# A change to a kernel

A Trainium2 kernel in raw Bass. Each change is traced through the code before it is run; then its result is given, and at the end why.

## The inputs

From the reference program:

~~~python
kernel_name = 'mk_decoder_postln_d1_seqx_r4_5d1401'
~~~

The reference program's inputs, by name, type and shape:

~~~text
x: float32 [32, 112, 256]
ctx_1024: float32 [32, 375, 256]
L0_attn_Wq: float32 [256, 256]
L0_attn_bq: float32 [256]
L0_attn_Wk: float32 [256, 256]
L0_attn_bk: float32 [256]
L0_attn_Wv: float32 [256, 256]
L0_attn_bv: float32 [256]
L0_attn_Wo: float32 [256, 256]
L0_attn_bo: float32 [256]
L0_xattn_in_proj_weight: float32 [768, 256]
L0_xattn_in_proj_bias: float32 [768]
L0_xattn_out_proj_weight: float32 [256, 256]
L0_xattn_out_proj_bias: float32 [256]
L0_xattn_lambda_q1: float32 [8]
L0_xattn_lambda_k1: float32 [8]
L0_xattn_lambda_q2: float32 [8]
L0_xattn_lambda_k2: float32 [8]
L0_ffn_gate_w: float32 [8, 256]
L0_ffn_w1: float32 [8, 1024, 256]
L0_ffn_w2: float32 [8, 256, 1024]
L0_ffn_w3: float32 [8, 1024, 256]
~~~

## The kernel

This version passes the check below. Parts that the changes do not touch are left out, as marked.

~~~python
from contextlib import ExitStack
import concourse.bass as bass
from concourse import mybir
F32 = mybir.dt.float32
F16 = mybir.dt.float16
I32 = mybir.dt.int32
ACT = mybir.ActivationFunctionType
ALU = mybir.AluOpType
AX = mybir.AxisListType
B, T, D = 32, 112, 256
S, SC = 375, 125
H, DH = 16, 16
KD = D // 128
NT = B * T
EXP, FF = 8, 1024
# ... lines 16 to 18 left out
VROW = H * VW
TERMS = 3
STACK = TERMS * 32
PAIRS = H // 2
WSCALE = 64.0
WCOLS = 2 * KD * FF + FF // 128 * D
CUTS = B // EXP
CUT = WCOLS // CUTS
class Phase:
    def __init__(self, nc, ctx, name):
        self.nc, self.ctx, self.name, self.semaphores = nc, ctx, name, []
        ctx.callback(self.close)
# ... lines 31 to 33 left out
    def sb(self, name, shape, dt):
        return self.ctx.enter_context(self.nc.sbuf_tensor(f"{self.name}_{name}", shape, dt))
    def ps(self, name, shape, dt=F32):
        return self.ctx.enter_context(self.nc.psum_tensor(f"{self.name}_{name}", shape, dt))
    def sem(self, name):
        self.semaphores.append(self.nc.alloc_semaphore(f"{self.name}_{name}"))
        return self.semaphores[-1]
    def sems(self, name, n):
        return [self.sem(f"{name}{i}") for i in range(n)]
# ... lines 43 to 54 left out
    def count(self, per, lag=0, off=None):
# ... lines 56 to 60 left out
def wait_alone(eng, sem, value, holds):
    eng.wait_ge(*holds)
    wait(eng, sem, value)
def wait(eng, sem, value):
    if not isinstance(value, int) or value > 0:
        eng.wait_ge(sem, value)
def pipeline(eng, body, count, unroll, first, lead, lag):
    for c in range(-lead, count + lag):
# ... lines 69 to 74 stand in the diff
V_TILES = 4
PX_GROUPS_AT = ((0, 1), (2, 3), (4, 5), (6, 7))
PC_GROUPS_AT = ((0,), (1,), (2, 3), (4, 5))
def groups_before(n):
    u, r = divmod(n, 4)
    return 26 * u + (8 + 6 * (r - 1) if r else 0)
def turned_before(n):
    u, r = divmod(n, 4)
    return 10 * u + (4 + 2 * (r - 1) if r else 0)
def halves_stored(n):
    if n < 0:
        return 0
    u, r = divmod(n, 4)
    return (96 * u + (64 if r == 0 else 96)) if r % 2 == 0 else (64 * u + (32 if r == 1 else 64))
def values_stored(n):
    u, r = divmod(n, 4)
    return 16 * (u + (1 if r == 2 else 0)) if r % 2 == 0 else 16 * (2 * u + (1 if r == 1 else 2))
# ... lines 92 to 104 stand in the diff
    parts = 4
    step_at = {"turn": (1, -4), "row0": (1, 1), "heads": (2, -2), "query": (2, -4), "out0": (3, -1), "proj": (3, -2)}
    names = list(step_at)
    on = lambda b: 0 <= b < B
    is_px = lambda n: n % 4 == 0
    with ExitStack() as ctx:
        ph = Phase(nc, ctx, "front")
        w = ph.sb("w", [128, 6, KD, D], F32)
        w_hi = ph.sb("w_hi", [128, 6, KD, D], F16)
        w_lo = ph.sb("w_lo", [128, 6, KD, D], F16)
# ... lines 115 to 119 left out
        src = ph.sb("src", [128, 2, KD, PC_W], F32)
        src_hi = ph.sb("src_hi", [128, 2, KD, PC_W], F16)
        src_lo = ph.sb("src_lo", [128, 2, KD, PC_W], F16)
        t_hi = ph.sb("t_hi", [128, 2, 4, PC_W], F16)
        t_lo = ph.sb("t_lo", [128, 2, 4, PC_W], F16)
        v = ph.sb("v", [SC, 2, V_TILES, VROW], F32)
        val = ph.sb("val", [T, 2, CHUNK, VROW + 16], F32)
        kst = ph.sb("kst", [STACK + 1, 2, PAIRS, PX_W], F16)
        qst = ph.sb("qst", [STACK + 1, 2, 2, PAIRS, PX_W], F16)
        mx = ph.sb("mx", [T, nb, H], F32)
        neg_mx = ph.sb("neg_mx", [H, nb, T], F16)
# ... lines 131 to 143 left out
        y_hi = ph.sb("y_hi", [128, nb, KD, T], F16)
        y_lo = ph.sb("y_lo", [128, nb, KD, T], F16)
        q_hi = ph.sb("q_hi", [128, nb, KD, T], F16)
        q_lo = ph.sb("q_lo", [128, nb, KD, T], F16)
        bank_max = ph.ps("bank_max", [128, 512])
        bank_score = [ph.ps(f"bank_score{i}", [128, 512]) for i in range(2)]
# ... lines 150 to 153 left out
        w_hi_ready, w_ready, consts_loaded, ident_ready, zeros_ready, ones_ready = (ph.sem(s) for s in (
            "w_hi_ready", "w_ready", "consts_loaded", "ident_ready", "zeros_ready", "ones_ready"))
        early_zeros, early_ones, early_loaded = (ph.sem(s) for s in ("early_zeros", "early_ones", "early_loaded"))
        src_loaded, halves_out, values_out = ph.sems("src_loaded", 2), ph.sems("halves_out", 2), ph.sems("values_out", 2)
        src_hi_ready, src_ready, group_full, t_hi_ready, group_read = (ph.sem(s) for s in (
            "src_hi_ready", "src_ready", "group_full", "t_hi_ready", "group_read"))
        stack_loaded = ph.sems("stack_loaded", 2)
        row_loaded, x_loaded, x_stored, side_stored = (ph.sems(s, nb) for s in (
            "row_loaded", "x_loaded", "x_stored", "side_stored"))
        max_full, max_read, scores_full, probs_ready, probs_used, out_read = (ph.sem(s) for s in (
            "max_full", "max_read", "scores_full", "probs_ready", "probs_used", "out_read"))
        full = {n: ph.sem(f"full_{n}") for n in names}
        read = {n: ph.sem(f"read_{n}") for n in names}
        recip_ready, stats_ready, mv_ready, x_bias_ready, small_ready, y_ready, y_hi_ready, q_hi_ready = (
            ph.sem(s) for s in ("recip_ready", "stats_ready", "mv_ready", "x_bias_ready", "small_ready", "y_ready",
# ... lines 169 to 174 left out
        v_out = cross_v.rearrange("(c j p) n -> p c j n", j=V_TILES, p=SC)
# ... lines 176 to 181 left out
        with nc.Block() as block:
            @block.sync
            def _(sp):
                def load_src(n):
# ... lines 186 to 188 left out
                    where = px_src[:, :, bass.ts(n // 4, PX_W)] if is_px(n) else pc_src[:, :, bass.ts(pc_item(n), PC_W)]
                    sp.dma_start(src[:, n % 2, :, 0:width(n)], where).then_inc(src_loaded[n % 2], 16)
# ... lines 191 to 208 left out
                def store_turned(n, i):
                    s = n % 2
                    wait(sp, group_read, groups_before(n) + KD * (i + 1))
                    for half, tile in enumerate((t_hi, t_lo)):
                        if is_px(n):
                            where = (stack_q, stack_k)[i][n // 4, half].rearrange("(m p) n -> p m n", p=128)
                        else:
                            where = cross_k[half].rearrange("(m p) n -> p m n", p=128)[:, :, bass.ts(pc_item(n), PC_W)]
# ... lines 217 to 221 left out
                def load_stacks(n):
# ... lines 223 to 227 left out
                    wait(sp, scores_full, parts * (4 * u - 4))
                    for term, half in enumerate((0, 1, 0)):
                        sp.dma_start(kst[32 * term:32 * term + 32, s],
                                     stack_q[u, half].rearrange("(q g) n -> q g n", g=PAIRS)).then_inc(stack_loaded[s], 16)
                    for term, half in enumerate((0, 0, 1)):
                        for i in range(2):
                            row = 32 * term + 16 * i
                            sp.dma_start(qst[row:row + 16, s, i],
                                         stack_k[u, half].rearrange("(q g) n -> q g n", g=PAIRS)[16 * i:16 * i + 16]
                                         ).then_inc(stack_loaded[s], 16)
                for c in range(-4, B + 4):
# ... lines 239 to 241 left out
                    if on(c + 3):
                        b = c + 3
                        wait(sp, x_bias_ready, b - nb + 1)
                        sp.dma_start(x_in[:, b % nb], a["x"][bass.ts(b, T), :]).then_inc(x_loaded[b % nb], 16)
                    load_stacks(n - 1)
                    if on(c + 1):
                        b = c + 1
                        at = slice((b % CHUNK) * T, (b % CHUNK + 1) * T)
                        wait(sp, read["row0"], b + 1)
                        sp.dma_start(qst[STACK:STACK + 1, (b // CHUNK) % 2, :, :, at].rearrange("o u g t -> o (u g) t"),
                                     neg_mx[:, b % nb]).then_inc(row_loaded[b % nb], 16)
                    if 0 <= n < ITEMS:
                        store_turned(n, 0)
                    if on(c - 3):
                        b = c - 3
                        wait(sp, y_ready, b + 1)
                        sp.dma_start(x1[bass.ts(b, T), 0:D], y[:, b % nb]).then_inc(x_stored[b % nb], 16)
                    if on(c - 4):
                        b = c - 4
                        wait(sp, read["query"], b + 1)
                        for half, tile in enumerate((q_hi, q_lo)):
                            sp.dma_start(cross_q[half].rearrange("(m p) n -> p m n", p=128)[:, :, bass.ts(b, T)],
                                         tile[:, b % nb]).then_inc(side_stored[b % nb], 16)
                    if 0 <= n < ITEMS and is_px(n):
                        store_turned(n, 1)
                    if c == B:
                        for p in range(2):
# ... lines 269 to 274 stand in the diff
                    sp.wait_ge(halves_out[p], halves_stored(ITEMS - 2 + p))
                    sp.wait_ge(values_out[p], values_stored(ITEMS - 2 + p))
                for p in range(nb):
# ... lines 278 to 284 stand in the diff
                    if not 0 <= n < ITEMS:
                        return
                    s, cols = n % 2, slice(0, width(n))
                    wait(pool, src_loaded[s], 16 * (n // 2 + 1))
                    wait(pool, group_full, groups_before(n - 1) if n else 0)
                    pool.tensor_copy(src_hi[:, s, :, cols], src[:, s, :, cols]).then_inc(src_hi_ready, 1)
                    wait(pool, src_hi_ready, n + 1)
                    pool.tensor_tensor(src_lo[:, s, :, cols], src[:, s, :, cols], src_hi[:, s, :, cols],
# ... lines 293 to 297 left out
                pool.memset(kst[STACK:STACK + 1], 1.0).then_inc(ones_ready, 1)
                pool.wait_ge(ones_ready, 3)
                for i, constant in enumerate((-0.5, EPS, -1.0)):
                    pool.memset(power[:, i:i + 1], constant).then_inc(ident_ready, 1)
                pool.memset(ident[:], 0.0).then_inc(ident_ready, 1)
                pool.wait_ge(ident_ready, 4)
# ... lines 304 to 310 stand in the diff
                    if on(c):
                        p = c % nb
                        wait(pool, x_loaded[p], 16 * (c // nb + 1))
                        wait(pool, read["proj"], c - nb + 1)
                        pool.tensor_tensor(x_bias[:, p], x_in[:, p], b_out[:], ALU.add).then_inc(x_bias_ready, 1)
                    if on(c - 3):
# ... lines 317 to 328 left out
            def _(act):
# ... lines 330 to 341 left out
                for c in range(-4, B + 4):
                    n = c + 4
                    for e in range(parts):
                        if e == 1 and on(c - 1):
                            b = c - 1
                            wait(act, probs_used, parts * (b + 1))
                            wait(act, full["out0"], b - 1)
                            nc.scalar.activation(outs[:, b % 2], bank_out[:, 0:4 * T], ACT.Copy).then_inc(out_read, 1)
                        if on(c):
                            k = parts * c + e
                            wait(act, scores_full, k + 1)
                            wait(act, probs_used, k - 3)
                            nc.scalar.activation(probs[:, k % 4], bank_score[e % 2][0:T, 0:4 * T], ACT.Exp,
                                                 scale=SELF_SCALE).then_inc(probs_ready, 1)
# ... lines 356 to 369 left out
                        if e == 1 and on(c + 1):
                            b = c + 1
                            wait(act, full["row0"], b + 1)
                            wait(act, row_loaded[b % nb], 16 * (b // nb))
                            nc.scalar.activation(neg_mx[:, b % nb], bank_of("row0")[0:H, 0:T], ACT.Copy, scale=-1.0).then_inc(read["row0"], 1)
# ... lines 375 to 391 left out
            def _(dve):
                nc.vector.memset(qst[:], 0.0).then_inc(zeros_ready, 1)
                nc.vector.memset(cqst[:], 0.0).then_inc(early_zeros, 1)
# ... lines 395 to 399 left out
                def evacuate(n, j):
# ... lines 401 to 413 left out
                    if is_px(n):
                        u = n // 4
                        wait(dve, probs_used, parts * (4 * u - 4))
                        rows, out, i = T, val[:, u % 2, tile, 0:VROW], 0
                    else:
                        wait(dve, values_out[s], values_stored(n) - 16)
                        rows, out, i = SC, v[:, s, tile], 1
                    nc.vector.tensor_tensor(out.rearrange("p (h w) -> p h w", w=VW)[:, :, 0:DH],
                                            bank[0:rows, 0:D].rearrange("p (h w) -> p h w", w=DH),
                                            bias_v[0:rows, i].rearrange("p (h w) -> p h w", w=DH), ALU.add).then_inc(group_read, 1)
                for c in range(-4, B + 4):
                    n = c + 4
                    for e in range(parts):
                        if e == 1 and on(c - 3):
                            wait(dve, stats_ready, c - 2)
                        if on(c + lead):
                            b = c + lead
                            wait(dve, max_full, parts * b + e + 1)
                            nc.vector.tensor_reduce(mx[:, b % nb].rearrange("p (u g) -> p u g", u=2)[:, :, 2 * e:2 * e + 2],
                                                    bank_max[0:T, 0:4 * T].rearrange("p (u g t) -> p u g t", u=2, t=T),
                                                    AX.X, ALU.max).then_inc(max_read, 1)
# ... lines 435 to 472 left out
            def _(pe):
                pe.wait_ge(ident_ready, 5)
                def project(n, j):
# ... lines 476 to 488 left out
                    for at, (kd, wt, xt) in enumerate(terms):
# ... lines 490 to 493 left out
                        else:
                            rows = T if is_px(n) else SC
                            at_row = (j - turned) * rows
                            last = nc.tensor.matmul(bank[0:rows, 0:D], xt[:, s, kd, at_row:at_row + rows], wt[:, i, kd, :], **flags)
                    last.then_inc(group_full, 1)
                def scores(b, e):
                    s, cols = (b // CHUNK) % 2, slice((b % CHUNK) * T, (b % CHUNK + 1) * T)
                    if e == 0:
                        wait(pe, row_loaded[b % nb], 16 * (b // nb + 1))
                    wait(pe, probs_ready, parts * b + e - 1)
                    for at in range(2):
                        g = 2 * e + at
                        last = nc.tensor.matmul(bank_score[e % 2][0:T, at * 2 * T:(at + 1) * 2 * T], kst[:, s, g, cols],
                                                qst[:, s, :, g, cols], start=True, stop=True)
                    last.then_inc(scores_full, 1)
                def maxima(b, e):
                    s, cols = (b // CHUNK) % 2, slice((b % CHUNK) * T, (b % CHUNK + 1) * T)
                    if e == 0:
                        wait(pe, stack_loaded[s], 144 * (b // CHUNK // 2 + 1))
                    wait(pe, max_read, parts * b + e)
                    for u in range(2):
                        for at in range(2):
                            g = 2 * e + at
                            last = nc.tensor.matmul(bank_max[0:T, (2 * u + at) * T:(2 * u + at + 1) * T],
                                                    qst[0:STACK, s, u, g, cols], kst[0:STACK, s, g, cols], start=True, stop=True)
                    last.then_inc(max_full, 1)
                def weigh(b, e):
                    u, tile = divmod(b, CHUNK)
# ... lines 522 to 525 left out
                    wait(pe, probs_ready, k + 1)
# ... lines 527 to 530 left out
                    last.then_inc(probs_used, 1)
                def step(c, name):
# ... lines 533 to 540 left out
                    if name == "row0":
                        wait(pe, max_read, parts * (b + 1))
                        last = nc.tensor.transpose(bank[0:H, 0:T], mx[:, p], ident[0:T, 0:T])
                    elif name == "out0":
# ... lines 545 to 547 left out
                    elif name == "heads":
# ... lines 549 to 551 left out
                    elif name == "proj":
# ... lines 553 to 555 left out
                    elif name == "turn":
# ... lines 557 to 559 left out
                    elif name == "query":
# ... lines 561 to 567 left out
                for c in range(-4, B + 4):
# ... lines 569 to 572 left out
                    for e in range(parts):
                        todo = groups_at(n, e)
                        if on(c):
                            scores(c, e)
                        if on(c + lead):
                            maxima(c + lead, e)
# ... lines 579 to 588 left out
ROW = D + 4
CAP = NT + 256
BLOCK = 256
BT = BLOCK // 128
BLOCKS = (2 * NT + EXP * (BLOCK - 1)) // BLOCK
FC = FF // 128
DUMMY = EXP * CAP
# ... lines 596 to 598 left out
UNITS = 2 * H
GROUPS, CHUNKS = UNITS // 4, S // SC
PARTS = GROUPS * CHUNKS
CROSS_SCALE = 1.0 / (DH // 2) ** 0.5
STEP_AT = {"score": (0, -2), "row1": (3, 0), "out1": (7, -1), "heads": (11, -1), "proj": (13, -1),
           "row0": (15, 1), "out0": (18, 0), "turn": (22, -1)}
READ_AT = {"score": (1, -2), "row1": (4, 0), "out1": (8, -1), "heads": (12, -1), "proj": (14, -1),
# ... lines 606 to 618 left out
    for n, (lo, hi) in enumerate(ROUTE_GROUPS):
        start = lo + 2 * (c - hi - 2)
        if c >= hi + 2 and start < hi:
            return n, range(start, min(start + 2, hi))
    return None, ()
def cross(nc, a, cross_k, cross_q, cross_v, x1, w_halves, routed, rows, table_i, table_f, w, kst, qst):
    nb = CROSS_RING
# ... lines 626 to 632 stand in the diff
        w_out = ph.sb("w_out", [128, KD, D], F32)
        b_out = ph.sb("b_out", [T, D], F32)
        val = ph.sb("val", [SC, nb, CHUNKS * VROW + 16], F32)
        mx = ph.sb("mx", [T, nb, UNITS], F32)
        neg_mx = ph.sb("neg_mx", [16, nb, 2, T], F16)
        probs = ph.sb("probs", [SC, PROBS, 4 * T], F32)
        outs = ph.sb("outs", [128, 2, 4 * T], F32)
# ... lines 640 to 654 left out
        ew_half = ph.sb("ew_half", [128, 2, CUT], F16)
        y_t = ph.sb("y_t", [128, nb, KD, T], F32)
        score = ph.sb("score", [T, B, EXP], F32)
# ... lines 658 to 662 left out
        both = ph.sb("both", [T, B, EXP], F16)
        slot_i = ph.sb("slot_i", [T, 2, B], I32)
# ... lines 665 to 668 left out
        earlier = ph.sb("earlier", [T, T], F16)
        ones = ph.sb("ones", [T, 128], F16)
# ... lines 671 to 679 left out
        tb = {n: ph.sb(n, [128, BLOCKS], F32) for n in ("first", "used", "off", "off2", "row", "wexp")}
# ... lines 681 to 685 left out
        coef = ph.sb("coef", [T, 8, 2], F32)
        bank_max = [ph.ps(f"bank_max{i}", [128, 2, 512]) for i in range(2)]
        bank_score = [ph.ps(f"bank_score{i}", [128, 512]) for i in range(2)]
        bank_out = ph.ps("bank_out", [128, 512])
        bank = ph.ps("bank_step", [128, 512])
        consts_loaded, consts_ready, ident_ready, stacks_ready, lam_ready, lam_prod_ready = (ph.sem(s) for s in (
# ... lines 692 to 699 stand in the diff
        recip_ready, weight_ready, heads_ready, stats_ready, mv_ready, x_bias_ready, small_ready, y_ready = (
            ph.sem(s) for s in ("recip_ready", "weight_ready", "heads_ready", "stats_ready", "mv_ready",
                                "x_bias_ready", "small_ready", "y_ready"))
        ew_loaded, ew_stored, ew_big_ready, ew_hi_ready, ew_ready = (ph.sem(s) for s in (
            "ew_loaded", "ew_stored", "ew_big_ready", "ew_hi_ready", "ew_ready"))
        route_consts, route_ops, gap_ready, ex_ready, both_ready, rank_full, rank_read, slots_ready, scattered = (
            ph.sem(s) for s in ("route_consts", "route_ops", "gap_ready", "ex_ready", "both_ready", "rank_full", "rank_read",
                                "slots_ready", "scattered"))
        table_ops, pad_ready, padding_ready, padded, w_first = (ph.sem(s) for s in (
            "table_ops", "pad_ready", "padding_ready", "padded", "w_first"))
# ... lines 710 to 716 stand in the diff
            @block.sync
            def _(sp):
                sp.dma_start(w_out[:], a["xo_t"].rearrange("(k p) n -> p k n", p=128)).then_inc(consts_loaded, 16)
                sp.dma_start(b_out[:], a["xbo"][None, :].to_broadcast([T, D])).then_inc(consts_loaded, 16)
                sp.dma_start(gate_w[:], a["gate_t"].rearrange("(k p) n -> p k n", p=128)).then_inc(consts_loaded, 16)
                for i in range(4):
                    sp.dma_start(lam_in[:, i], a[f"lambda{i}"][None, :].to_broadcast([T, DH // 2])).then_inc(consts_loaded, 16)
                sp.wait_ge(stacks_ready, 1)
                def load(b):
                    p = b % nb
                    wait(sp, scores_full, PARTS * (b - nb + 1))
                    wait(sp, probs_used, PARTS * (b - nb + 1))
                    if b >= 2:
                        load_cross(sp, b, cross_k, cross_q, kst, qst, loaded[p])
                    sp.dma_start(val[:, p, 0:CHUNKS * VROW].rearrange("p (c n) -> p c n", c=CHUNKS),
                                 cross_v.rearrange("(b c p) n -> p b c n", c=CHUNKS, p=SC)[:, b]).then_inc(val_loaded[p], 16)
                    wait(sp, x_bias_ready, b - nb + 1)
                    sp.dma_start(x_in[:, p], x1[bass.ts(b, T), :]).then_inc(x_loaded[p], 16)
# ... lines 735 to 742 stand in the diff
                    if on(c + lead + 1):
                        load(c + lead + 1)
                    if on(c + 1):
                        row(c + 1, 0)
                    if c == B:
                        wait(sp, ew_stored, 16 * CUTS)
# ... lines 749 to 752 left out
                for e in range(EXP):
                    at = sp.value_load(pad_row[0:1, e:e + 1], min_val=0, max_val=DUMMY - BLOCK)
                    sp.dma_start(routed[bass.ds(at, BLOCK), :].rearrange("(p j) n -> p j n", j=BT), pad[:]).then_inc(padded, 16)
# ... lines 756 to 759 left out
            def _(pool):
                pool.dma_start(ew[:], a["experts"][0]).then_inc(ew_loaded, 16)
                pool.memset(val[:, :, CHUNKS * VROW:], 0.0).then_inc(stacks_ready, 1)
# ... lines 763 to 775 left out
                pool.iota(rows[:, :, D:D + 1], pattern=[[T, B], [0, 1]], base=0, channel_multiplier=1, **small_numbers).then_inc(route_consts, 1)
# ... lines 777 to 789 left out
                def scatter(n, b):
                    wait(pool, slots_ready, n + 1)
                    for k in range(2):
                        pool.indirect_dma_start(routed[:, :], bass.IndirectOffsetOnAxis(ap=slot_i[:, k, b:b + 1], axis=0),
                                                rows[:, b, :], None).then_inc(scattered, 16)
                def split_weights(b):
                    wait(pool, ew_loaded, 16 * (b + 1))
                    wait(pool, ew_stored, 16 * b)
                    for i in range(pieces):
                        cols = slice(i * piece, (i + 1) * piece)
# ... lines 800 to 832 left out
                pool.wait_ge(ew_stored, 16 * B)
                pool.wait_ge(scattered, 32 * B)
            @block.scalar
            def _(act):
# ... lines 837 to 839 left out
                def half_out(b, h):
                    wait(act, probs_used, PARTS * b + (h + 1) * PARTS // 2)
                    wait(act, full[f"out{h}"], b)
                    nc.scalar.activation(outs[:, h], bank_out[:, 0:4 * T], ACT.Copy).then_inc(out_read[h], 1)
                def step_read(b, name):
                    p = b % nb
# ... lines 846 to 852 stand in the diff
                        nc.scalar.activation(heads_t[:, p], bank[:, 0:KD * T].rearrange("p (k t) -> p k t", k=KD),
                                             ACT.Copy).then_inc(read[name], 1)
                    elif name == "turn":
                        wait(act, full["score"], b - nb + 1)
                        nc.scalar.activation(y_t[:, p], bank[:, 0:KD * T].rearrange("p (k t) -> p k t", k=KD),
                                             ACT.Copy).then_inc(read[name], 1)
                    elif name == "score":
                        nc.scalar.activation(score[:, b], bank[0:T, 0:EXP], ACT.Copy).then_inc(read[name], 1)
                for c in range(first, last):
                    for e in range(PARTS):
                        if on(c):
                            n = PARTS * c + e
                            wait(act, scores_full, n + 1)
                            wait(act, probs_used, n + 1 - PROBS)
                            nc.scalar.activation(probs[:, e % PROBS], bank_score[e % 2][0:SC, 0:4 * T], ACT.Exp,
                                                 scale=CROSS_SCALE).then_inc(probs_ready, 1)
# ... lines 869 to 871 left out
                        if e == NORMALISE_AT and on(c - 1):
# ... lines 873 to 875 left out
                            nc.scalar.activation(rows[:, b, 0:D], r[:, p], ACT.Identity, scale=small[:, p, 1:2],
                                                 bias=small[:, p, 3:4]).then_inc(y_ready, 1)
                        for name in ("row1", "heads", "row0", "turn", "score"):
# ... lines 879 to 888 left out
            def _(dve):
# ... lines 890 to 905 left out
                def normalise(b, h):
                    p = b % nb
                    name = f"out{h}"
                    us = slice(16 * h, 16 * h + 16)
# ... lines 910 to 926 left out
                def route(n, at):
# ... lines 928 to 930 left out
                    s = score[:, lo:hi]
# ... lines 932 to 935 left out
                    if at == 2:
                        wait(dve, read["score"], hi)
# ... lines 938 to 940 left out
                    elif at == 3:
# ... lines 942 to 944 left out
                    elif at == 4:
                        after(3)
                        tt(pick[:, 0:size], equal[:, 0:size], of_expert(prio[:]), ALU.mult).then_inc(route_ops, 1)
                    elif at == 5:
                        after(4)
                        reduce(top[:, 0:size], pick[:, 0:size], AX.X, ALU.max).then_inc(route_ops, 1)
                    elif at == 6:
                        after(5)
                        tt(onehot[:, 0, 0:size], pick[:, 0:size], of_batch(top[:, 0:size]), ALU.is_equal).then_inc(route_ops, 1)
                    elif at == 7:
# ... lines 955 to 957 left out
                    elif at == 8:
                        after(7)
                        reduce(best[:, 1, 0:size], second[:, 0:size], AX.X, ALU.max).then_inc(route_ops, 1)
                    elif at == 9:
# ... lines 962 to 964 left out
                    elif at == 10:
                        after(9)
                        tt(pick[:, 0:size], equal[:, 0:size], of_expert(prio[:]), ALU.mult).then_inc(route_ops, 1)
                    elif at == 11:
                        after(10)
                        reduce(top[:, 0:size], pick[:, 0:size], AX.X, ALU.max).then_inc(route_ops, 1)
                    elif at == 12:
                        after(11)
                        tt(onehot[:, 1, 0:size], pick[:, 0:size], of_batch(top[:, 0:size]), ALU.is_equal).then_inc(route_ops, 1)
                    elif at == 13:
                        after(12)
                        tt(both[:, lo:hi], onehot[:, 0, 0:size], onehot[:, 1, 0:size], ALU.add).then_inc(both_ready, 1)
                    elif at == 14:
                        nc.vector.scalar_tensor_tensor(out=absv[:, 0:size], in0=s, scalar=-1.0, in1=s,
                                                       op0=ALU.mult, op1=ALU.max).then_inc(route_ops, 1)
                    elif at == 15:
# ... lines 981 to 983 left out
                    elif at == 16:
# ... lines 985 to 988 left out
                    elif at == 17:
# ... lines 990 to 992 left out
                    elif at == 18:
                        after(17)
                        reduce(den[:, :, 0:size], picked[:, :, 0:size], AX.X, ALU.add).then_inc(route_ops, 1)
                    elif at == 19:
                        after(18)
                        for i in range(2):
                            nc.vector.reciprocal(rows[:, lo:hi, D + 2 + i], den[:, i, 0:size]).then_inc(route_ops, 1)
                    elif at == 20:
                        tt(named[:, 0:size], onehot[:, 0, 0:size], of_expert(expert[:]), ALU.mult).then_inc(route_ops, 1)
                    elif at == 21:
                        after(21)
                        reduce(rows[:, lo:hi, D + 1], named[:, 0:size], AX.X, ALU.add).then_inc(route_ops, 1)
                    elif at == PARTS + 5:
# ... lines 1006 to 1009 left out
                    elif at == PARTS + 6:
# ... lines 1011 to 1014 left out
                    elif at == PARTS + 7:
                        after(25)
                        reduce(slot[:, :, 0:size], pos[:, :, 0:size], AX.X, ALU.add).then_inc(route_ops, 1)
                    elif at == PARTS + 8:
                        after(26)
                        nc.vector.tensor_copy(slot_i[:, :, lo:hi], slot[:, :, 0:size]).then_inc(slots_ready, 1)
                for c in range(first, last):
                    for e in range(PARTS):
                        g, k = divmod(e, CHUNKS)
                        if e == AGGREGATE_AT and on(c - 1):
                            wait(dve, stats_ready, c)
                        if k != 1 and on(c + lead):
# ... lines 1027 to 1033 stand in the diff
                            nc.vector.bn_aggr(mv[:, p], stats[:, p]).then_inc(mv_ready, 1)
                        for h in range(2):
                            at, lag = READ_AT[f"out{h}"]
                            if at == e and on(c + lag):
                                normalise(c + lag, h)
                        if e == READ_AT["proj"][0] and on(c - 1):
                            b = c - 1
# ... lines 1041 to 1051 left out
                        if n is not None:
                            route(n, PARTS + e)
# ... lines 1054 to 1075 left out
                then(tt(tb["off2"][:], tb["off"][:], tb["used"][:], ALU.mult))
                then(v.scalar_tensor_tensor(out=tb["row"][:], in0=table_f[:, 0], scalar=float(CAP), in1=tb["off2"][:],
                                            op0=ALU.mult, op1=ALU.add))
                then(v.tensor_scalar(tb["wexp"][:], table_f[:, 0], float(EXP - 1), float(CUTS), ALU.min, ALU.mult))
                v.tensor_scalar(table_f[:, 1], block_no[:], float(BLOCK), None, ALU.mult)
                then(v.tensor_copy(table_i[:, 0], tb["row"][:]))
                then(v.tensor_copy(table_i[:, 1], tb["wexp"][:]))
# ... lines 1083 to 1108 stand in the diff
                    if g == 0:
                        wait(pe, val_loaded[p], 16 * (b // nb + 1))
                    if at == 0:
                        wait(pe, out_read[1 - h], b + h)
                    for k in range(CHUNKS):
                        e = g * CHUNKS + k
                        wait(pe, probs_ready, PARTS * b + e + 1)
                        for i in range(4):
                            col = k * VROW + (2 * g + i // 2) * VW
                            last = nc.tensor.matmul(bank_out[32 * i:32 * i + 32, at * T:(at + 1) * T],
                                                    val[:, p, col:col + 32], probs[:, e % PROBS, i * T:(i + 1) * T],
                                                    start=k == 0, stop=k == CHUNKS - 1)
                        last.then_inc(probs_used, 1)
                def step(c, name):
# ... lines 1123 to 1131 left out
                    if name in ("row0", "row1"):
                        h = int(name[-1])
                        wait(pe, max_read, 2 * GROUPS * b + GROUPS * (h + 1))
                        last = nc.tensor.transpose(bank[0:16, 0:T], mx[:, p, 16 * h:16 * h + 16], ident[0:T, 0:T])
                    elif name in ("out0", "out1"):
# ... lines 1137 to 1143 left out
                    elif name == "heads":
# ... lines 1145 to 1147 left out
                    elif name == "proj":
# ... lines 1149 to 1153 left out
                    elif name == "turn":
                        wait(pe, y_ready, b + 1)
                        for k in range(KD):
                            last = nc.tensor.transpose(bank[:, k * T:(k + 1) * T], rows[:, b, 128 * k:128 * k + 128], ident[0:T, 0:T])
                    elif name == "score":
# ... lines 1159 to 1162 left out
                def rank(n):
# ... lines 1164 to 1167 left out
                    wait(pe, read["row1"], min(hi + 3, B))
                    wait(pe, read["score"], min(hi + 1, B))
                    wait(pe, both_ready, n + 1)
                    flat = both[:, lo:hi].rearrange("p b e -> p (b e)")
                    nc.tensor.matmul(bank[0:T, 0:size * EXP], earlier[:], flat, start=True, stop=size == 1)
                    for back in range(1, size):
                        nc.tensor.matmul(bank[0:T, back * EXP:size * EXP], ones[:, 0:T], both[:, lo:hi - back].rearrange("p b e -> p (b e)"),
                                         start=False, stop=back == size - 1)
                    for i in range(size):
                        last = nc.tensor.matmul(bank[:, 256:256 + EXP], ones[:], both[:, lo + i], start=i == 0, stop=i == size - 1)
                    last.then_inc(rank_full, 1)
# ... lines 1179 to 1188 stand in the diff
                                weigh(b, before)
                        for name, (at, lag) in STEP_AT.items():
                            if at == e and on(c + lag):
                                step(c, name)
                        n = ended_group(c - 2)
                        if e == RANK_AT and n is not None:
                            rank(n)
def experts(nc, routed, weights, w, table_i, table_f, y_out):
    with ExitStack() as ctx:
        ph = Phase(nc, ctx, "experts")
        rows = ph.sb("rows", [128, 2, BT, ROW], F32)
        x_hi = ph.sb("x_hi", [128, 2, KD, BLOCK], F16)
        x_lo = ph.sb("x_lo", [128, 2, KD, BLOCK], F16)
        gated = ph.sb("gated", [128, 2, BLOCK], F32)
        hid = ph.sb("hid", [128, 2, BLOCK], F32)
        h_hi = ph.sb("h_hi", [128, 2, FC, BLOCK], F16)
        h_lo = ph.sb("h_lo", [128, 2, FC, BLOCK], F16)
# ... lines 1206 to 1218 left out
        ident_ready = ph.sem("ident_ready")
        w_loaded, rows_loaded, y_stored = ph.sems("w_loaded", 2), ph.sems("rows_loaded", 2), ph.sems("y_stored", 2)
        x_turned, x_hi_ready, x_ready, h_full, gated_ready, hid_ready, h_hi_ready, h_ready, y_full, y_ready = (
            ph.sem(n) for n in ("x_turned", "x_hi_ready", "x_ready", "h_full", "gated_ready", "hid_ready",
                                "h_hi_ready", "h_ready", "y_full", "y_ready"))
        meta, meta2, meta_done = (ph.sem(n) for n in ("meta", "meta2", "meta_done"))
        def cols(p, half, col, n):
            return w[:, p, col // CUT, half, col % CUT:col % CUT + n]
        w13 = lambda p, half, mat, k, f: cols(p, half, (mat * KD + k) * FF + f * 128, 128)
        w2 = lambda p, half, f: cols(p, half, 2 * KD * FF + f * D, D)
        with nc.Block() as block:
            @block.sync
            def _(sp):
                def body(s):
# ... lines 1233 to 1235 left out
                    row = sp.value_load(table_i[0:1, 0, bass.ds(j, 1)], min_val=0, max_val=DUMMY)
                    expert = sp.value_load(table_i[0:1, 1, bass.ds(j, 1)], min_val=0, max_val=CUTS * (EXP - 1))
                    wait(sp, x_turned, s.count(1, -1))
                    wait_alone(sp, meta_done, s.count(1, -1), (ident_ready, 2))
                    sp.dma_start(rows[:, p], routed[bass.ds(row, BLOCK), :].rearrange("(i p) n -> p i n", p=128)).then_inc(rows_loaded[p], 16)
# ... lines 1241 to 1243 left out
                    sp.dma_start(w[:, p].rearrange("p q h n -> p q (h n)"), weights[bass.ds(expert, CUTS)].rearrange("q p h n -> p q (h n)")).then_inc(w_loaded[p], 16)
                pipeline(sp, body, BLOCKS, 2, 3, 1, 0)
            @block.gpsimd
            def _(pool):
# ... lines 1248 to 1251 left out
                def body(s):
# ... lines 1253 to 1256 left out
                    for i in range(BT):
                        wait(pool, y_ready, s.count(BT, 0, i + 1))
                        pool.indirect_dma_start(y_out[:, :], bass.IndirectOffsetOnAxis(ap=dest_i[:, p, i:i + 1], axis=0),
# ... lines 1260 to 1264 left out
            def _(act):
# ... lines 1266 to 1275 left out
                def body(s):
# ... lines 1277 to 1293 left out
                    elif s.live(1):
# ... lines 1295 to 1297 left out
            def _(dve):
# ... lines 1299 to 1308 left out
                def destinations(s):
                    p, j = s.slot(), s.item()
                    col = lambda c: rows[:, p, :, D + c]
                    wait(dve, rows_loaded[p], s.uses() * 16)
                    wait(dve, y_stored[p], (s.uses() - 1) * (16 * BT))
                    nc.vector.tensor_tensor(first[:, p], col(1), table_f[:, 0, bass.ds(j, 1)].to_broadcast([128, BT]), ALU.is_equal).then_inc(meta, 1)
# ... lines 1315 to 1321 left out
                    nc.vector.scalar_tensor_tensor(out=spare[:, p], in0=col(1), scalar=0.0,
                                                   in1=table_f[:, 1, bass.ds(j, 1)].to_broadcast([128, BT]),
# ... lines 1324 to 1329 left out
                def body(s):
# ... lines 1331 to 1343 left out
                    elif s.live(1):
# ... lines 1345 to 1347 left out
            def _(pe):
                pe.wait_ge(ident_ready, 2)
                def turn(s):
# ... lines 1351 to 1353 left out
                    for k in range(KD):
                        for i in range(BT):
                            last = nc.tensor.transpose(bank_x[:, k * BLOCK + i * 128:k * BLOCK + i * 128 + 128],
                                                       rows[:, p, i, k * 128:(k + 1) * 128], ident[:])
                    last.then_inc(x_turned, 1)
                def body(s):
# ... lines 1360 to 1376 left out
                    for f in range(FC):
                        wait(pe, h_ready, s.count(FC, 0, f + 1))
                        for i in range(BT):
                            if f == 0:
                                wait(pe, y_ready, s.count(BT, -1, i + 1))
                            for n, (ht, wh) in enumerate(((h_hi, 0), (h_hi, 1), (h_lo, 0))):
                                end = f == FC - 1 and n == TERMS - 1
# ... lines 1384 to 1388 left out
def finish(nc, rows, y_in, out):
    chunks = 4
    n = B // chunks
    with ExitStack() as ctx:
        ph = Phase(nc, ctx, "finish")
# ... lines 1394 to 1402 left out
        stored, consts_ready, half_sum, sum_ready, stats_ready, mv_ready, small, out_ready = (
            ph.sem(s) for s in ("stored", "consts_ready", "half_sum", "sum_ready", "stats_ready", "mv_ready",
                                "small", "out_ready"))
        batches = lambda a: a.rearrange("(c i t) n -> c t i n", c=chunks, i=n)
        x = rows[:, :, 0:D].rearrange("t (c i) n -> t c i n", c=chunks)
# ... lines 1408 to 1456 left out
def decoder(nc, a):
    dram = lambda name, shape, dt: nc.dram_tensor(name, shape, dt)
    with ExitStack() as ctx:
        stack_q = dram("stack_q", [B // CHUNK, 2, D, PX_W], F16)
        stack_k = dram("stack_k", [B // CHUNK, 2, D, PX_W], F16)
        cross_q = dram("cross_q", [2, D, NT], F16)
        cross_k = dram("cross_k", [2, D, B * S], F16)
        cross_v = dram("cross_v", [B * S, VROW], F32)
        x1 = dram("x1", [NT, D], F32)
# ... lines 1466 to 1473 stand in the diff
        rows = ctx.enter_context(nc.sbuf_tensor("rows", [T, B, ROW], F32))
        w = ctx.enter_context(nc.sbuf_tensor("w", [128, 2, CUTS, 2, CUT], F16))
        cross(nc, a, cross_k, cross_q, cross_v, x1, w_halves, routed, rows, table_i, table_f, w, ckst, cqst)
        experts(nc, routed, w_halves, w, table_i, table_f, y)
        finish(nc, rows, y, a["out"])
def kernel(x, ctx_1024, L0_attn_Wq, L0_attn_bq, L0_attn_Wk, L0_attn_bk, L0_attn_Wv, L0_attn_bv, L0_attn_Wo, L0_attn_bo,
# ... lines 1480 to 1487 left out
    def units(a):
        lead = a.shape[:-1]
        return np.moveaxis(a.reshape(*lead, PAIRS, 2, DH), -3, -1).reshape(*lead, D)
# ... lines 1491 to 1495 left out
    arrays = {
        "x": x,
        "x_t": x.T,
        "ctx_t": np.asarray(ctx_1024).reshape(B * S, D).T,
# ... lines 1500 to 1519 left out
    return got.reshape(B, T, D)
~~~

## The check

Each version is built for the chip and then run in the instruction-level simulator with its race detector on. The run must end, and the outputs must be finite and agree with the reference within bounds. A version can fail by a data race, a semaphore race, a deadlock, NaN or inf, wrong values, a read of memory that it has not written, or a refusal by the build. The simulator fills memory that was never written with NaN and refuses most reads of bytes that still belong to an earlier tile. The race detector takes semaphore waits and drains, with what follows from them, as order. Queue order serves between TensorE's matmuls and transposes, except in the row-tile case below; on another engine it does not order a compute instruction's write after an earlier compute instruction's read, whatever the distance. It also counts as data races, when nothing orders them, two engines on one PSUM bank and 32-partition quadrant, reads included; two matmuls from different row tiles of one tiling mode into one bank and quadrant; and two Pool instructions in which different Q7 cores both read or both write the same 16 partitions, the cores being counted from each operand's start partition. A wait on an engine's compute instruction covers its earlier compute instructions. Most reads of SBUF or PSUM bytes last written under another tensor's name are refused, padding included.

## Change 1, to the kernel above

~~~diff
--- before.py
+++ after.py
@@ -69,6 +69,7 @@
         body(Step(None, c, unroll, count))
 SELF_SCALE = 1.0 / D ** 0.5
 CROSS_RING = 3
+TILE_ROWS = 16 * TERMS
 CHUNK = 4
 PX_W, PC_W = CHUNK * T, 500
 ITEMS = B
@@ -92,13 +93,15 @@
 def load_cross(sp, b, cross_k, cross_q, kst, qst, sem):
     p = b % CROSS_RING
     for term, half in enumerate((0, 1, 0)):
-        sp.dma_start(kst[32 * term:32 * term + 32, p],
-                     cross_k[half].rearrange("(g r) n -> r g n", r=32)[:, :, bass.ts(b, S)]).then_inc(sem, 16)
+        src = cross_k[half].rearrange("(g j r) n -> j r g n", j=2, r=16)
+        for j in range(2):
+            row = 64 * j + 16 * term
+            sp.dma_start(kst[row:row + 16, p], src[j, :, :, bass.ts(b, S)]).then_inc(sem, 16)
     for term, half in enumerate((0, 0, 1)):
         src = cross_q[half].rearrange("(g i r) n -> i r g n", i=4, r=8)
         for i in range(4):
-            row = 32 * term + 8 * i
-            sp.dma_start(qst[row:row + 8, p, :, i * T:(i + 1) * T], src[i, :, :, bass.ts(b, T)]).then_inc(sem, 16)
+            row = 64 * (i // 2) + 16 * term + 8 * (i % 2)
+            sp.dma_start(qst[row:row + 8, p, :, (i % 2) * T:(i % 2 + 1) * T], src[i, :, :, bass.ts(b, T)]).then_inc(sem, 16)
 def front(nc, a, stack_q, stack_k, cross_q, cross_k, cross_v, x1, ckst, cqst):
     nb = 4
     lead = 2
@@ -269,6 +272,7 @@
                             wait(sp, halves_out[p], halves_stored(ITEMS - 2 + p))
                             wait(sp, side_stored[p], 32)
                         wait(sp, early_zeros, 1)
+                        wait(sp, early_ones, 1)
                         for b in range(2):
                             load_cross(sp, b, cross_k, cross_q, ckst, cqst, early_loaded)
                 for p in range(2):
@@ -278,7 +282,7 @@
                     uses = (B - 1 - p) // nb + 1
                     sp.wait_ge(x_stored[p], 16 * uses)
                     sp.wait_ge(side_stored[p], 32 * uses)
-                sp.wait_ge(early_loaded, 16 * 30)
+                sp.wait_ge(early_loaded, 2 * 16 * 6 * TERMS)
             @block.gpsimd
             def _(pool):
                 def split_src(n):
@@ -304,7 +308,7 @@
                 pool.affine_select(out=ident[:], in_=ident[:], compare_op=ALU.not_equal, fill=1.0, base=0,
                                    pattern=[[-1, 128]], channel_multiplier=1).then_inc(ident_ready, 1)
                 pool.wait_ge(ident_ready, 5)
-                pool.memset(ckst[STACK:STACK + 1], 1.0).then_inc(early_ones, 1)
+                pool.memset(ckst[:], 1.0).then_inc(early_ones, 1)
                 pool.wait_ge(early_ones, 1)
                 pool.wait_ge(consts_loaded, 16 * 8)
                 for c in range(-4, B + 4):
@@ -626,7 +630,7 @@
     lead = 1
     names = list(STEP_AT)
     on = lambda b: 0 <= b < B
-    pair_w = 4 * T
+    units_of = lambda m: m.rearrange("p (h j g i) -> p h g i j", h=2, j=2, i=2)
     with ExitStack() as ctx:
         ph = Phase(nc, ctx, "cross")
         ident = ph.sb("ident", [128, 128], F32)
@@ -692,8 +696,8 @@
             "consts_loaded", "consts_ready", "ident_ready", "stacks_ready", "lam_ready", "lam_prod_ready"))
         loaded, val_loaded, x_loaded = (ph.sems(s, nb) for s in ("loaded", "val_loaded", "x_loaded"))
         row_loaded = [ph.sems(f"row_loaded{h}_", nb) for h in range(2)]
-        max_full, max_read, scores_full, probs_ready, probs_used = (ph.sem(s) for s in (
-            "max_full", "max_read", "scores_full", "probs_ready", "probs_used"))
+        max_full, max_read, half_full, scores_full, probs_ready, probs_used = (ph.sem(s) for s in (
+            "max_full", "max_read", "half_full", "scores_full", "probs_ready", "probs_used"))
         out_read = ph.sems("out_read", 2)
         full = {n: ph.sem(f"full_{n}") for n in names}
         read = {n: ph.sem(f"read_{n}") for n in names}
@@ -710,7 +714,7 @@
         pieces = 3
         piece = CUT // pieces
         consts = 7
-        loads = 16 * TERMS * 5
+        loads = 16 * TERMS * 6
         stacks_loaded = lambda b: loads * (b // nb + (0 if b % nb < 2 else 1))
         first, last = -lead - 1, B + 3
         with nc.Block() as block:
@@ -735,8 +739,10 @@
                 def row(b, h):
                     p = b % nb
                     wait(sp, read[f"row{h}"], b + 1)
-                    sp.dma_start(qst[STACK:STACK + 1, p, 4 * h:4 * h + 4, :].rearrange("o g (i t) -> o (g i) t", t=T),
-                                 neg_mx[:, p, h]).then_inc(row_loaded[h][p], 16)
+                    for j in range(2):
+                        at = 64 * j + TILE_ROWS
+                        sp.dma_start(qst[at:at + 1, p, 4 * h:4 * h + 4, :].rearrange("o g (i t) -> o (g i) t", t=T),
+                                     neg_mx[8 * j:8 * j + 8, p, h]).then_inc(row_loaded[h][p], 16)
                 for c in range(first, last):
                     if on(c):
                         row(c, 1)
@@ -846,7 +852,7 @@
                     wait(act, full[name], b + 1)
                     if name in ("row0", "row1"):
                         h = int(name[-1])
-                        wait(act, row_loaded[h][p], 16 * (b // nb))
+                        wait(act, row_loaded[h][p], 32 * (b // nb))
                         nc.scalar.activation(neg_mx[:, p, h], bank[0:16, 0:T], ACT.Copy, scale=-1.0).then_inc(read[name], 1)
                     elif name == "heads":
                         wait(act, full["proj"], b - nb + 1)
@@ -1027,7 +1033,7 @@
                             b = c + lead
                             n = 2 * g + k // 2
                             wait(dve, max_full, 2 * GROUPS * b + n + 1)
-                            nc.vector.tensor_reduce(mx[:, b % nb, 2 * n:2 * n + 2], bank_max[n % 2][0:T, :, 0:S],
+                            nc.vector.tensor_reduce(units_of(mx[:, b % nb])[:, g // 4, g % 4, k // 2], bank_max[n % 2][0:T, :, 0:S],
                                                     AX.X, ALU.max).then_inc(max_read, 1)
                         if e == AGGREGATE_AT and on(c - 1):
                             p = (c - 1) % nb
@@ -1083,26 +1089,46 @@
             @block.tensor
             def _(pe):
                 pe.wait_ge(ident_ready, 5)
-                def scores(b, e):
-                    g, k = divmod(e, CHUNKS)
+                def before_scores(b, e):
                     p = b % nb
                     if e == 0:
                         wait(pe, loaded[p], stacks_loaded(b))
                     if e % (PARTS // 2) == 0:
-                        wait(pe, row_loaded[e // (PARTS // 2)][p], 16 * (b // nb + 1))
+                        wait(pe, row_loaded[e // (PARTS // 2)][p], 32 * (b // nb + 1))
                     wait(pe, probs_ready, PARTS * b + e - 1)
-                    nc.tensor.matmul(bank_score[e % 2][0:SC, 0:pair_w], kst[:, p, g, k * SC:(k + 1) * SC], qst[:, p, g, :],
-                                     start=True, stop=True).then_inc(scores_full, 1)
-                def maxima(b, n):
+                def score(b, e, j):
+                    g, k = divmod(e, CHUNKS)
                     p = b % nb
-                    if n == 0:
+                    rows = slice(64 * j, 64 * j + TILE_ROWS + 1)
+                    return nc.tensor.matmul(bank_score[e % 2][0:SC, 2 * j * T:2 * (j + 1) * T], kst[rows, p, g, k * SC:(k + 1) * SC],
+                                            qst[rows, p, g, :], start=True, stop=True)
+                def maximum(b, n, j):
+                    g, i = divmod(n, 2)
+                    p = b % nb
+                    if n == 0 and j == 1:
                         wait(pe, loaded[p], stacks_loaded(b))
-                    wait(pe, max_read, 2 * GROUPS * b + n - 1)
-                    for i in range(2):
-                        u = 2 * n + i
-                        last = nc.tensor.matmul(bank_max[n % 2][0:T, i, 0:S], qst[0:STACK, p, u // 4, (u % 4) * T:(u % 4 + 1) * T],
-                                                kst[0:STACK, p, u // 4, :], start=True, stop=True)
-                    last.then_inc(max_full, 1)
+                    if j == 1:
+                        wait(pe, max_read, 2 * GROUPS * b + n - 1)
+                    rows = slice(64 * j, 64 * j + TILE_ROWS)
+                    return nc.tensor.matmul(bank_max[n % 2][0:T, j, 0:S], qst[rows, p, g, i * T:(i + 1) * T],
+                                            kst[rows, p, g, :], start=True, stop=True)
+                def scores_and_maxima(c, e):
+                    b, (g, k) = c + lead, divmod(e, CHUNKS)
+                    first_tile = 1 if k == 2 else 0
+                    if on(c):
+                        before_scores(c, e)
+                        score(c, e, first_tile).then_inc(half_full, 1)
+                    if on(b):
+                        if k == 0:
+                            maximum(b, 2 * g, 1)
+                            maximum(b, 2 * g, 0).then_inc(max_full, 1)
+                        elif k == 1:
+                            maximum(b, 2 * g + 1, 1)
+                        else:
+                            maximum(b, 2 * g + 1, 0).then_inc(max_full, 1)
+                    if on(c):
+                        wait(pe, half_full, PARTS * c + e + 1)
+                        score(c, e, 1 - first_tile).then_inc(scores_full, 1)
                 def weigh(b, g):
                     p = b % nb
                     h, at = divmod(g, GROUPS // 2)
@@ -1179,10 +1205,7 @@
                 for c in range(first, last):
                     for e in range(PARTS):
                         g, k = divmod(e, CHUNKS)
-                        if on(c):
-                            scores(c, e)
-                        if k != 1 and on(c + lead):
-                            maxima(c + lead, 2 * g + k // 2)
+                        scores_and_maxima(c, e)
                         if k == 1:
                             b, before = (c, g - 1) if g else (c - 1, GROUPS - 1)
                             if on(b):
@@ -1466,8 +1489,8 @@
         w_halves = dram("w_halves", [B, 128, 2, CUT], F16)
         routed = dram("routed", [DUMMY + BLOCK, ROW], F32)
         y = dram("y", [3 * NT + BLOCKS * BLOCK, D], F32)
-        ckst = ctx.enter_context(nc.sbuf_tensor("ckst", [STACK + 1, CROSS_RING, PAIRS, S], F16))
-        cqst = ctx.enter_context(nc.sbuf_tensor("cqst", [STACK + 1, CROSS_RING, PAIRS, 4 * T], F16))
+        ckst = ctx.enter_context(nc.sbuf_tensor("ckst", [64 + TILE_ROWS + 1, CROSS_RING, PAIRS, S], F16))
+        cqst = ctx.enter_context(nc.sbuf_tensor("cqst", [64 + TILE_ROWS + 1, CROSS_RING, PAIRS, 2 * T], F16))
         table_i = ctx.enter_context(nc.sbuf_tensor("table_i", [128, 2, BLOCKS], I32))
         table_f = ctx.enter_context(nc.sbuf_tensor("table_f", [128, 2, BLOCKS], F32))
         front(nc, a, stack_q, stack_k, cross_q, cross_k, cross_v, x1, ckst, cqst)
~~~

### Trace

1. The hunks, in order.
 - Constant `TILE_ROWS = 16 * TERMS` = 48.
 - `load_cross`: six kst DMAs and twelve qst DMAs, to rows 64j + 16·term and 64(i//2) + 16·term + 8(i%2), with qst columns (i%2)·T.
 - `front`, sync: a wait on `early_ones`, and the final `early_loaded` count.
 - `front`, Pool: the memset covers all of `ckst`.
 - `cross`: `pair_w` becomes `units_of`; semaphore `half_full` is added; `loads` becomes 16·TERMS·6.
 - `row`: two DMAs per half, to rows 48 and 112; the ACT and PE waits on `row_loaded` go to multiples of 32.
 - DVE: the maxima reduce writes a strided part of `mx`.
 - PE: `scores` and `maxima` become `before_scores`, `score`, `maximum` and `scores_and_maxima`, on `bank_score`, `bank_max` and two row tiles.
 - `decoder`: `ckst` and `cqst` get 113 partitions, and `cqst` rows shrink from 4T to 2T.

2. Does the new row layout keep the products? Group g of `cross_k` has 32 rows. "(g j r) n -> j r g n" puts row 32g + 16j + r at partition 64j + 16·term + r. `cross_q` row 32g + 8i + r goes to 64(i//2) + 16·term + 8(i%2) + r, columns (i%2)·T. For i = 3, term 2: partition 64 + 32 + 8 = 104 to 111, columns 112 to 223. The k side of unit 3 is cross_k rows 32g + 24 to 31, so j = 1, r = 8 to 15, partition 64 + 32 + 8 = 104. They meet. The term pairs (0,0), (1,0), (0,1) are as before. Destination shapes [16, 8, 375] and [8, 8, 112] equal the sources. All data rows lie in 0 to 47 and 64 to 111.

3. Who writes the other bytes? Off-diagonal q blocks come from `nc.vector.memset(cqst[:], 0.0)`, over all three slots, and no DMA writes them later. Rows 48 and 112 of kst must be ones: `pool.memset(ckst[:], 1.0)` gives all 113 partitions, and no load touches those two rows. Rows 49 to 63 are outside every matmul slice. The memset now overlaps the loaded rows, so could it race with the early loads? `wait(sp, early_ones, 1)` stands before both calls of `load_cross`. Pool reaches the increment before its main loop, and the sync wait is at c == B, so no cycle arises. Slot 2 is loaded in the next phase by the same sync queue, later than this wait.

4. Counts. One `load_cross` issues 6 + 12 = 18 DMAs, 288 increments; `loads` = 16·3·6 = 288. The early pair gives 576 and `2 * 16 * 6 * TERMS` = 576. For b = 2, `stacks_loaded` is 288; b = 3 gives 288 on slot 0, its first counted load; b = 31 (slot 1) gives 2880, being ten loads for b = 4, 7, ..., 31. These agree.

5. Row transfers. `neg_mx[8 * j:8 * j + 8, p, h]` is [8, T]; the target "o (g i) t" is [1, 8, T]. Two DMAs add 32 to `row_loaded[h][p]`. PE waits for 32(b//nb + 1), ACT for 32(b//nb). The Trainium skill's DMA page warns that two DMAs sharing a semaphore can satisfy a partial count. Here each wait asks for the whole sum of everything issued: the next pair on that slot, for b + 3, needs `read[row h]` at b + 4, which ACT gives only after its own wait for the current pair. No early mix is possible. Does the row write hit a score still reading slot p? `load(b)` earlier on the same queue waited for `scores_full` at 24(b − 2), which covers b − 3. Closed.

6. Does unit order survive in `mx`? 32 = h2·j2·g4·i2, so g = 4 is inferred. The reduce for n = 2g + k//2 writes index 16(g//4) + 8j + 2(g%4) + k//2, j = 0, 1: a [T, 2] output with step 8, matching the [T, 2, S] input reduced over X. Example g = 5, k = 2: indices 19 and 27. `row1` transposes columns 16 to 31, so they land in partitions 3 and 11 of `neg_mx`. DMA j = 0 takes position 3, which is group 1 of the half (g = 5), i = 1; DMA j = 1 takes position 3 of its eight. `maximum(b, 11, j)` uses tile j, group 5, columns T to 2T. That agrees. Each half h still gets eight reduces, so the `max_read` thresholds in `step` hold. `row0` at e = 15 needs n up to 7, issued by e = 11.

7. PE row tiles. Operands start at partition 0 or 64 with 48 or 49 rows, for both operands, so they fit 64-row tiles. Both `score` calls of one e write `bank_score[e % 2]`, partitions 0 to 124, from different row tiles. That would be a bank conflict if unordered. The first carries `.then_inc(half_full, 1)` and the second follows `wait(pe, half_full, PARTS * c + e + 1)`. At c = 0, e = 0 the count is 1 after the first; at c = 31, e = 23 it is 768 = 24·32. The one increment per e precedes its wait, so no self-deadlock. The next user of that bank, e + 2, waits for `probs_ready` at 24b + e + 1, which is the exp of e, itself after `scores_full`. Across batches at e = 0 it waits for 24b − 1, which includes the exp of e = 22 of b − 1, same parity. At k = 2 the order of tiles flips, but these waits do not depend on it.

8. Does the second `start=True` harm the first half? The Trainium skill's PSUM page says it clears bits, not data, over the bank; each score is one finished matmul with its own columns, 0 to 223 and 224 to 447, so the first half stays.

9. Maxima. `bank_max[i]` is [128, 2, 512] fp32, two banks, and j picks the bank, so tile j always writes bank j. No two row tiles meet there. `max_full` sits only on j = 0, issued after j = 1. The tensor engine page says matmuls complete in program order, so the wait covers both. For n = 2g + 1, j = 1 goes out at k = 1 and j = 0 at k = 2. The `max_read` wait at j = 1, 16b + n − 1, proves the reduce of n − 2, for both banks. The middle trip b = 10, n = 7: wait 166, reads through n = 5. At n = 0 the same count reaches n = 14 of the batch before. The load wait also stands at j = 1, which is issued first.

10. Could the new order deadlock? `scores_full` for e now follows the maxima of e. At e = 3g + 1 PE waits for the reduce that DVE makes at position 3g − 1. PE has by then issued its second score and printed steps through 3g, so ACT can serve scores through 3g. The new `max_read` wait comes one position earlier than before. The printed read positions are one after the step positions, such as score (0, −2) and (1, −2), so DVE work before 3g − 1 needs PE work issued earlier. Some routing positions are left out; none shows a need beyond that.

11. Reuse of stacks: `scores_full` at the last e of b − 3 comes after the first tile through `half_full`, and the maxima of b − 3 were issued a whole batch earlier. The load may overwrite them. `ckst` keeps its bytes per partition and `cqst` halves, so space does not grow. ACT reads the same 4T columns in the same unit order, i = 2j + i', so `weigh` sees its old layout.

12. Weighing. No fault was found. The riskiest access is the second row tile's write into `bank_score[e % 2]`, closed by `wait(pe, half_full, PARTS * c + e + 1)`. The next is the whole-tensor memset of `ckst`, closed by the wait on `early_ones`. What remains is an omitted line that uses `pair_w` or the old `mx` order. The forecast is a pass.

Verdict before the run: it passes the check (chance of passing: 88 in 100).

### Result

The version passed the check. It also gave the right result on a Trainium2 chip.

## Why change 1 passed

A near version failed with a data race:

~~~text
PsumBankConflict: PSUM bank conflict (core 0): PE WRITE(cross_bank_score0) and the earlier PE WRITE(cross_bank_score0) both use PSUM bank 4, partitions 0-31, and nothing orders them: the earlier instruction is PE instruction #3298 and engine PE is only synchronized with PE instructions through #3295. PSUM collision: two Tensor Engine matmuls from different row tiles (stationary operands at SBUF partitions 0 and 64, tiling mode 64x128) write the same PSUM bank quadrant (partitions 0-124 and 0-124) without ordering. The PE array runs different row tiles of one tiling mode concurrently; on trn2 this is NRT error 1004 (PSUM_COLLISION) at 4 or more fp32 columns per matmul and silently wrong sums  [cut]
~~~

From that version to this one:

~~~diff
--- before.py
+++ after.py
@@ -1118,7 +1118,5 @@
                     if on(c):
                         before_scores(c, e)
-                        half = score(c, e, first_tile)
-                        if not on(b):
-                            half.then_inc(half_full, 1)
+                        score(c, e, first_tile).then_inc(half_full, 1)
                     if on(b):
                         if k == 0:
@@ -1130,6 +1128,5 @@
                             maximum(b, 2 * g + 1, 0).then_inc(max_full, 1)
                     if on(c):
-                        if not on(b):
-                            wait(pe, half_full, PARTS * (c - B + lead) + e + 1)
+                        wait(pe, half_full, PARTS * c + e + 1)
                         score(c, e, 1 - first_tile).then_inc(scores_full, 1)
                 def weigh(b, g):
~~~

The pass depends on keeping the two row tiles apart. Both `score` calls of one `e` write `bank_score[e % 2]`, partitions 0 to 124, from stationary operands at partitions 0 and 64. The rule comes from the tensor tiling statement on the Trainium skill's PSUM page and from the message: different row tiles of one tiling mode must not write one bank and quadrant unordered, and queue order does not count there.

Here the first `score` carries `.then_inc(half_full, 1)`, and `wait(pe, half_full, PARTS * c + e + 1)` stands before the second. There is one increment per `e`, so each threshold is met exactly by that first matmul, up to 768.

The near version made both lines conditional on `not on(b)`. While the next batch existed, only maxima stood between the two scores, with no wait on the first score. Its run reports the earlier write as PE #3298 and PE as synchronized with PE instructions only through #3295, both writes being to `cross_bank_score0`. The message does not give the two calls; they are likely the halves of one `e`.

`bank_max` needs no such wait, because `j` selects the bank. Reuse of a score bank is held by `probs_ready`.

The trace in hindsight. The forecast was right. Step 7 decided it: it named the bank shared by two row tiles and closed it with the `half_full` pair, counted to 768 = 24·32. Recounted: 288 per load, 576 early, 2880 at b = 31, 166 at b = 10 and n = 7, indices 19 and 27. Step 10 rested partly on left-out routing positions, and step 12 left open an unseen use of `pair_w` or the old `mx` order; the pass settles both. The chip result was also right.

To carry over. When one matmul is split over two row tiles of one tiling mode that write the same PSUM bank and quadrants, check that a PE wait that covers the first matmul, or an explicit drain, stands before the second on every trip, also where other matmuls stand between them.
